# A change to a kernel

A Trainium2 kernel in Tile for eight cores. Each change is traced through the code before it is run; then its result is given, and at the end why.

## The inputs

From the reference program:

~~~python
kernel_name = 'mk_vit_tower_d1_tok_img768_r4_bc7ff5'
~~~

The reference program's inputs, by name, type and shape, before any split over the cores:

~~~text
x: bfloat16 [32, 3, 96, 96]
L0_tok_W: bfloat16 [192, 768]
L0_tok_b: bfloat16 [192]
L0_tok_ln_w: bfloat16 [192]
L0_tok_ln_b: bfloat16 [192]
L0_attn_ln_gamma: bfloat16 [192]
L0_attn_ln_beta: bfloat16 [192]
L0_attn_w_qkv: bfloat16 [2304, 192]
L0_attn_w_out: bfloat16 [192, 768]
L0_attn_b_out: bfloat16 [192]
L0_ffn_wr: bfloat16 [16, 192]
L0_ffn_w1: bfloat16 [16, 768, 192]
L0_ffn_b1: bfloat16 [16, 768]
L0_ffn_w2: bfloat16 [16, 192, 768]
L0_ffn_b2: bfloat16 [16, 192]
~~~

## The kernel

This version passes the check below.

~~~python
from contextlib import ExitStack
from concourse import bass, mybir
from concourse.masks import make_identity
F32 = mybir.dt.float32
BF = mybir.dt.bfloat16
HF = mybir.dt.float16
ALU = mybir.AluOpType
ACT = mybir.ActivationFunctionType
AX = mybir.AxisListType
GROUPS = [list(range(8))]
EIGHT = ("core_a", "core_b", "hbm")
EPS = 1e-5
def input_shard_spec():
    return {
        "x": (EIGHT, None, None, None),
        "L0_ffn_w1": (EIGHT, None, None),
        "L0_ffn_b1": (EIGHT, None),
        "L0_ffn_w2": (EIGHT, None, None),
    }
def kernel(tc, ins, outs):
    with ExitStack() as es:
        body(tc, ins, outs, es)
def body(tc, ins, outs, es):
    nc = tc.nc
    x, out = ins["x"], outs[0]
    V, S, G, T = nc.vector, nc.scalar, nc.gpsimd, nc.tensor
    pool = es.enter_context(tc.sbuf_pool(name="sb", bufs=1))
    psum = es.enter_context(tc.psum_pool(name="ps", bufs=7))
    psw = es.enter_context(tc.psum_pool(name="psw", bufs=1))
    es.enter_context(tc.manual_schedule())
    def sb(shape, dt, name):
        return pool.tile(shape, dt, name=name)
    def ps(name):
        return psum.tile([128, 512], F32, name=name, tag="ps")
    def psh(name, dt=HF):
        return psum.tile([128, 1024], dt, name=name, tag="ps")
    warm_in = sb([128, 256], HF, "warm_in")
    warm_out = psw.tile([128, 512], F32, name="warm_out")
    V.memset(warm_in[:], 0.0)
    def warm(k, n=256):
        for _ in range(k):
            T.matmul(warm_out[:, 0:n], warm_in[:, 0:128], warm_in[:, 0:n], start=True, stop=True)
    S.preload_act_table_set("natural_log_exp_and_others")
    xt = sb([72, 1536], BF, "xt")
    xflat = x[:, :, :, :].rearrange("n c (b r) w -> (n c b) (r w)", b=6)
    nc.sync.dma_start(out=xt[:], in_=xflat)
    wT = sb([128, 6, 192], BF, "wT")
    nc.sync.dma_start_transpose(out=wT[:], in_=ins["L0_tok_W"][:, :])
    ident = sb([128, 128], HF, "ident")
    make_identity(nc, ident[:])
    rows = sb([1, 192 + 224], BF, "rows")
    lnw = sb([72, 192], BF, "lnw")
    lnb = sb([72, 192], BF, "lnb")
    gb = sb([2, 192], BF, "gb")
    b1r = sb([12, 128], BF, "b1r")
    G.dma_start(out=rows[:, 0:192], in_=ins["L0_tok_b"][:].unsqueeze(0))
    G.dma_start(out=rows[:, 192:384], in_=ins["L0_attn_b_out"][:].unsqueeze(0))
    G.dma_start(out=lnw[:], in_=ins["L0_tok_ln_w"][:].partition_broadcast(72))
    G.dma_start(out=lnb[:], in_=ins["L0_tok_ln_b"][:].partition_broadcast(72))
    G.dma_start(out=gb[0:1, :], in_=ins["L0_attn_ln_gamma"][:].unsqueeze(0))
    G.dma_start(out=gb[1:2, :], in_=ins["L0_attn_ln_beta"][:].unsqueeze(0))
    G.dma_start(out=b1r[:], in_=ins["L0_ffn_b1"][:, :].flatten().rearrange("(p f) -> p f", p=12))
    wr = sb([16, 192], BF, "wr")
    woN = sb([128, 768], BF, "woN")
    woN2 = sb([64, 768], BF, "woN2")
    nc.sync.dma_start(out=wr[:], in_=ins["L0_ffn_wr"][:, :])
    nc.sync.dma_start(out=woN[:], in_=ins["L0_attn_w_out"][0:128, :])
    nc.sync.dma_start(out=woN2[:], in_=ins["L0_attn_w_out"][128:192, :])
    wqA = sb([128, 1, 2304], BF, "wqA")
    wqB = sb([128, 1, 2304], BF, "wqB")
    nc.sync.dma_start_transpose(out=wqA[:], in_=ins["L0_attn_w_qkv"][:, 0:128])
    nc.sync.dma_start_transpose(out=wqB[:], in_=ins["L0_attn_w_qkv"][:, 64:192])
    b2r = sb([16, 192], BF, "b2r")
    woT = sb([128, 6, 192], BF, "woT")
    nc.sync.dma_start_transpose(out=woT[:], in_=ins["L0_attn_w_out"][:, :])
    nc.sync.dma_start(out=b2r[:], in_=ins["L0_ffn_b2"][:, :])
    w1A = sb([128, 1, 1536], BF, "w1A")
    w1B = sb([128, 1, 1536], BF, "w1B")
    w1f = ins["L0_ffn_w1"][:, :, :].rearrange("e f d -> (e f) d")
    nc.sync.dma_start_transpose(out=w1A[:], in_=w1f[:, 0:128])
    nc.sync.dma_start_transpose(out=w1B[:], in_=w1f[:, 64:192])
    w2T = sb([128, 6, 384], BF, "w2T")
    nc.sync.dma_start_transpose(out=w2T[:], in_=ins["L0_ffn_w2"][:, :, :].rearrange("e d f -> (e d) f"))
    ones = sb([128, 128], HF, "ones")
    V.memset(ones[:], 1.0)
    epst = sb([72, 2], F32, "epst")
    V.memset(epst[:, 0:1], EPS)
    neg1 = sb([72, 1], F32, "neg1")
    V.memset(neg1[:], -1.0)
    V.memset(epst[:, 1:2], EPS * EPS)
    V.memset(rows[:, 384:416], 0.0)
    Vbd = sb([128, 4, 6, 2, 64], HF, "Vbd")
    P = [sb([128, 6, 2, 64], HF, f"P{a}") for a in range(2)]
    Q = sb([128, 6, 176], HF, "Q")
    K = sb([128, 6, 144], HF, "K")
    zT = sb([128, 2, 144], HF, "zT")
    V.memset(zT[0:64, 1, :], 0.0)
    V.memset(Q[:, :, 144:176], 0.0)
    V.memset(Vbd[:], 0.0)
    onesbd = sb([128, 2, 64], HF, "onesbd")
    V.memset(onesbd[:], 0.0)
    V.memset(onesbd[0:64, 0, :], 1.0)
    V.memset(onesbd[64:128, 1, :], 1.0)
    identf = sb([72, 72], F32, "identf")
    G.tensor_copy(identf[:], ident[:72, :72])
    for a in range(2):
        G.memset(P[a][:], 0.0)
    tri = sb([72, 72], HF, "tri")
    G.affine_select(out=tri[:], in_=ones[:72, :72], compare_op=ALU.is_gt, fill=0.0, base=0,
                    pattern=[[1, 72]], channel_multiplier=-1)
    iot = sb([72, 48], HF, "iot")
    G.iota(iot[:], pattern=[[1, 48]], base=-256, channel_multiplier=0, allow_small_or_imprecise_dtypes=True)
    send = [sb([128, 8, 2, 48], HF, f"send{l}") for l in range(2)]
    recv = [sb([128, 8, 2, 48], HF, f"recv{l}") for l in range(2)]
    for l in range(2):
        G.memset(send[l][0:64, :, 1, :], 0.0)
    xr = sb([72, 2, 6, 8, 16], BF, "xr")
    xT = sb([128, 2, 432], BF, "xT")
    identb = sb([72, 72], BF, "identb")
    V.tensor_copy(identb[:], ident[:72, :72])
    xv = xt[:].rearrange("p (h r w q) -> p h w r q", h=2, r=8, w=6, q=16)
    pts = []
    warm(10)
    for h in range(2):
        V.tensor_copy(xr[:, h], xv[:, h])
        pt = psh(f"xp{h}", BF)
        for w in range(6):
            c0 = ((w % 2) * 3 + w // 2) * 72
            T.transpose(pt[:, c0:c0 + 72], xr[:, h, w].rearrange("p r q -> p (r q)"), identb[:])
        pts.append(pt)
    for h in range(2):
        src = pts[h][:, 0:432].rearrange("p (k c b) -> p k c b", c=3, b=6)
        dst = xT[:, h, :].rearrange("p (k b c) -> p k c b", c=3, b=6)
        (V.tensor_copy if h == 0 else S.copy)(dst, src)
    wrs = sb([16, 2], F32, "wrs")
    wrc = sb([16, 192], F32, "wrc")
    V.reduce_sum(wrs[:, 0:1], wr[:], AX.X)
    V.tensor_scalar(wrs[:, 1:2], wrs[:, 0:1], 1.0 / 192, None, ALU.mult)
    V.tensor_scalar(wrc[:], wr[:], wrs[:, 1:2], None, ALU.subtract)
    warm(1)
    yp = [ps("yp0"), ps("yp1")]
    for g in range(2):
        T.matmul(yp[g][:72, 0:192], ones[0:1, :72], rows[:, 0:192], start=True, stop=False)
    for h in range(2):
        for g in range(2):
            for c in range(3):
                T.matmul(yp[g][:72, 0:192], xT[:, h, g * 216 + c:(g + 1) * 216:3], wT[:, c * 2 + h, :],
                         start=False, stop=(h == 1 and c == 2))
    pv = psh("pv", BF)
    T.transpose(pv[:, 0:2], gb[:, 0:128], identb[:2, :2])
    T.transpose(pv[:, 2:4], gb[:, 64:192], identb[:2, :2])
    T.transpose(pv[:, 4:16], b1r[:], identb[:12, :12])
    T.transpose(pv[:, 16:17], rows[:, 192:320], identb[:1, :1])
    T.transpose(pv[0:64, 18:19], rows[:, 320:384], identb[:1, :1])
    vec = sb([128, 20], F32, "vec")
    S.copy(vec[:, 0:17], pv[:, 0:17])
    S.copy(vec[0:64, 18:19], pv[0:64, 18:19])
    wp = ps("wp")
    T.transpose(wp[:, 0:16], wrc[:, 0:128], identf[:16, :16])
    T.transpose(wp[0:64, 16:32], wrc[:, 128:192], identf[:16, :16])
    wrT = sb([128, 2, 16], F32, "wrT")
    S.copy(wrT[:, 0, :], wp[:, 0:16])
    S.copy(wrT[0:64, 1, :], wp[0:64, 16:32])
    wrH = sb([128, 2, 2, 16], BF, "wrH")
    G.tensor_copy(wrH[:, 0, 0, :], wrT[:, 0, :])
    G.tensor_copy(wrH[0:64, 1, 0, :], wrT[0:64, 1, :])
    G.tensor_tensor(wrH[:, 0, 1, :], wrT[:, 0, :], wrH[:, 0, 0, :], ALU.subtract)
    G.tensor_tensor(wrH[0:64, 1, 1, :], wrT[0:64, 1, :], wrH[0:64, 1, 0, :], ALU.subtract)
    def stats(src, tag):
        st = sb([72, 6], F32, tag + "st")
        mv = sb([72, 2], F32, tag + "mv")
        V.bn_stats(st[:], src)
        V.bn_aggr(mv[:], st[:])
        return mv
    def rstd(mv, s1, k, tag):
        r = sb([72, 2], F32, tag + "rs")
        S.activation(r[:, 0:1], mv[:, 1:2], ACT.Ln, bias=epst[:, k:k + 1], scale=s1)
        S.activation(r[:, 1:2], r[:, 0:1], ACT.Exp, scale=-0.5)
        return r[:, 1:2]
    h0 = sb([72, 2, 192], F32, "h0")
    hw = sb([72, 2, 192], F32, "hw")
    z = sb([72, 2, 192], HF, "z")
    mv0 = [stats(yp[g][:72, 0:192], f"l0{g}") for g in range(2)]
    r0 = [rstd(mv0[g], 1.0, 0, f"l0{g}") for g in range(2)]
    for g in range(2):
        V.scalar_tensor_tensor(hw[:, g, :], yp[g][:72, 0:192], mv0[g][:, 0:1], lnw[:], ALU.subtract, ALU.mult)
    mv1, r1 = [], []
    for g in range(2):
        V.scalar_tensor_tensor(h0[:, g, :], hw[:, g, :], r0[g], lnb[:], ALU.mult, ALU.add)
        mv1.append(stats(h0[:, g, :], f"l1{g}"))
        r1.append(rstd(mv1[g], 1.0 + EPS, 1, f"l1{g}"))
    for g in range(2):
        V.tensor_scalar(z[:, g, :], h0[:, g, :], mv1[g][:, 0:1], r1[g], ALU.subtract, ALU.mult)
    hp = ps("hp")
    warm(4)
    pw = ps("pw")
    for t in range(6):
        o = pw[:, t * 32:(t + 1) * 32]
        T.matmul(o, woN[:, t * 128:(t + 1) * 128], wrH[:, 0].rearrange("p k e -> p (k e)"), start=True, stop=False)
        T.matmul(o, woN2[:, t * 128:(t + 1) * 128], wrH[0:64, 1].rearrange("p k e -> p (k e)"), start=False, stop=True)
    for g in range(2):
        T.transpose(hp[:, g * 72:(g + 1) * 72], h0[:, g, 0:128], identf[:])
        T.transpose(hp[0:64, 144 + g * 72:144 + (g + 1) * 72], h0[:, g, 128:192], identf[:])
        warm(3)
    wps = sb([128, 6, 2, 16], F32, "wps")
    S.copy(wps[:], pw[:, 0:192].rearrange("p (t k e) -> p t k e", t=6, k=2))
    woX = sb([128, 6, 224], BF, "woX")
    wpf = sb([128, 6, 16], F32, "wpf")
    G.tensor_tensor(wpf[:], wps[:, :, 0, :], wps[:, :, 1, :], ALU.add)
    G.tensor_copy(woX[:, :, 192:208], wpf[:])
    G.tensor_tensor(woX[:, :, 208:224], wpf[:], woX[:, :, 192:208], ALU.subtract)
    G.tensor_copy(woX[:, :, 0:192], woT[:])
    h0T = sb([128, 2, 144], F32, "h0T")
    zp = [psh("zp0"), psh("zp1")]
    for g in range(2):
        for s in range(2):
            T.transpose(zp[s][:, g * 72:(g + 1) * 72], z[:, g, s * 64:s * 64 + 128], ident[:72, :72])
        warm(3 if g == 0 else 2)
    for s in range(2):
        lo = 64 * s
        src = zp[s][lo:128, 0:144].rearrange("p (k n b) -> p k n b", n=4, b=6)
        dst = zT[lo:128, s, :].rearrange("p (n k b) -> p k n b", n=4, b=6)
        sc, bi = vec[lo:128, 2 * s:2 * s + 1], vec[lo:128, 2 * s + 1:2 * s + 2]
        if s == 0:
            V.tensor_scalar(dst, src, sc, bi, ALU.mult, ALU.add)
        else:
            S.activation(dst, src, ACT.Identity, scale=sc, bias=bi)
    wqs = [wqA[:, 0, :], wqB[:, 0, :]]
    for t0 in range(0, 6, 3):
        for which, dst in ((0, Q), (1, K)):
            pq = ps("pq")
            for t in range(3):
                c0 = which * 768 + (t0 + t) * 128
                for s in range(2):
                    T.matmul(pq[:, t * 144:(t + 1) * 144], wqs[s][:, c0:c0 + 128], zT[:, s, :], start=(s == 0), stop=(s == 1))
            src = pq[:, 0:432].rearrange("p (t c) -> p t c", t=3)
            if which == 0:
                S.copy(dst[:, t0:t0 + 3, 0:144], src)
            else:
                V.tensor_copy(dst[:, t0:t0 + 3, :], src)
    pvv = [None] * 4
    def vmm(n):
        pvv[n] = ps("pvv")
        for s in range(2):
            for hh in range(2):
                T.matmul(pvv[n][hh * 64:hh * 64 + 36, 0:384], zT[:, s, n * 36:n * 36 + 36],
                         wqs[s][:, 1536:2304].rearrange("c (t h d) -> c h t d", t=6, h=2)[:, hh],
                         start=(s == 0), stop=(s == 1))
    def vcopy(E, n, hh):
        r = slice(hh * 64, hh * 64 + 36)
        E(Vbd[r, n, :, hh, :], pvv[n][r, 0:384].rearrange("p (t d) -> p t d", t=6))
    vmm(0)
    Sp = [[ps(f"S{A}{hh}") for hh in range(2)] for A in range(2)]
    for A in range(2):
        for t in range(6):
            for a in range(2):
                for hh in range(2):
                    n = 2 * A + a
                    T.matmul(Sp[A][hh][a * 64:a * 64 + 64, t * 36:t * 36 + 36],
                             Q[hh * 64:hh * 64 + 64, t, n * 36:n * 36 + 64],
                             K[hh * 64:hh * 64 + 64, t, n * 36:n * 36 + 36], start=True, stop=True)
    vmm(1)
    vcopy(S.copy, 0, 0)
    vcopy(S.copy, 0, 1)
    S.activation(h0T[:, 0, :], hp[:, 0:144], ACT.Identity, bias=vec[:, 16:17])
    S.activation(h0T[0:64, 1, :], hp[0:64, 144:288], ACT.Identity, bias=vec[0:64, 18:19])
    mx = [sb([128, 2, 6], F32, f"mx{A}") for A in range(2)]
    E = [sb([128, 2, 6, 36], F32, f"E{A}") for A in range(2)]
    for A in range(2):
        sv = [Sp[A][hh][:, 0:216].rearrange("p (t s) -> p t s", t=6) for hh in range(2)]
        for hh in range(2):
            V.reduce_max(mx[A][:, hh, :], sv[hh], AX.X)
        for hh in range(2):
            V.tensor_tensor(E[A][:, hh], sv[hh], mx[A][:, hh, :].unsqueeze(2).to_broadcast([128, 6, 36]), ALU.subtract)
    vmm(2)
    vmm(3)
    vcopy(S.copy, 1, 0)
    OT = sb([128, 6, 2, 3, 4, 6], HF, "OT")
    PT = [sb([128, 6, 2, 36], HF, f"PTs{A}") for A in range(2)]
    rd = [sb([128, 432], F32, f"rd{A}") for A in range(2)]
    pt, po, pd = [None] * 2, [None] * 2, [None] * 2
    def expo(A):
        S.activation(P[A][:, :, :, 0:36].rearrange("p t h s -> p h t s"), E[A][:], ACT.Exp, scale=0.125)
    def ptr(A):
        pt[A] = psh(f"PT{A}")
        for t in range(6):
            T.transpose(pt[A][:, t * 128:(t + 1) * 128], P[A][:, t].rearrange("p h s -> p (h s)"), ident[:])
        S.copy(PT[A][:], pt[A][:, 0:768].rearrange("p (t a s) -> p t a s", t=6, a=2)[:, :, :, 0:36])
    def sums(A):
        pd[A] = ps(f"D{A}")
        T.matmul(pd[A][:, 0:432], onesbd[:].rearrange("p h d -> p (h d)"), PT[A][:].rearrange("p t a s -> p (t a s)"), start=True, stop=True)
    def recip(A):
        S.activation(rd[A][:], pd[A][:, 0:432], ACT.Ln)
        S.activation(rd[A][:], rd[A][:], ACT.Exp, scale=-1.0)
    def av(A):
        po[A] = ps(f"O{A}")
        for t in range(6):
            for a in range(2):
                T.matmul(po[A][:, t * 72 + a * 36: t * 72 + a * 36 + 36],
                         Vbd[:, 2 * A + a, t].rearrange("p h d -> p (h d)"), PT[A][:, t, a, :], start=True, stop=True)
    def ot(A):
        for a in range(2):
            o = po[A][:, 0:432].rearrange("p (t a k b) -> p t a k b", t=6, a=2, k=6)[:, :, a]
            d = rd[A][:].rearrange("p (t a k b) -> p t a k b", t=6, a=2, k=6)[:, :, a]
            V.tensor_tensor(OT[:, :, :, :, 2 * A + a, :].rearrange("p t g w b -> p t (g w) b"), o, d, ALU.mult)
    pj = [None] * 2
    expo(0)
    vcopy(S.copy, 1, 1)
    warm(2)
    ptr(0)
    expo(1)
    warm(2)
    sums(0)
    recip(0)
    ptr(1)
    for n in (2, 3):
        for hh in range(2):
            vcopy(V.tensor_copy, n, hh)
    av(0)
    ot(0)
    sums(1)
    recip(1)
    av(1)
    ot(1)
    pj = [ps("pj0"), ps("pj1")]
    for g in range(2):
        o = pj[g][:72, 0:224]
        T.matmul(o, ones[0:1, :72], rows[:, 192:416], start=True, stop=False)
        T.matmul(pj[g][:72, 192:208], h0T[:, 0, g * 72:(g + 1) * 72], wrT[:, 0, :], start=False, stop=False)
        T.matmul(pj[g][:72, 192:208], h0T[0:64, 1, g * 72:(g + 1) * 72], wrT[0:64, 1, :], start=False, stop=False)
    warm(4)
    for g in range(2):
        o = pj[g][:72, 0:224]
        for t in range(6):
            T.matmul(o, OT[:, t, g].rearrange("p w n b -> p (w n b)"), woX[:, t, :], start=False, stop=(t == 5))
    lg = sb([72, 2, 16], F32, "lg")
    lgm = sb([72, 2, 16], F32, "lgm")
    m8 = sb([72, 2, 8], F32, "m8")
    M = sb([72, 2, 16], HF, "M")
    h1 = sb([72, 2, 192], F32, "h1")
    xb = sb([72, 2, 192], HF, "xb")
    nmu = sb([72, 2], F32, "nmu")
    nb = sb([72, 2], F32, "nb")
    ex = sb([72, 2, 16], F32, "ex")
    ssum = sb([72, 2], F32, "ssum")
    pp = ps("pp")
    pos = sb([72, 2, 16], HF, "pos")
    def lg_(g):
        V.reduce_sum(lg[:, g, :], pj[g][:72, 192:224].rearrange("p (k e) -> p e k", k=2), AX.X)
    def h1_(g):
        V.tensor_tensor(h1[:, g, :], h0[:, g, :], pj[g][:72, 0:192], ALU.add)
    def mask_(g):
        V.tensor_scalar(M[:, g, :], lg[:, g, :], m8[:, g, 1:2], None, ALU.is_ge)
    st2 = [sb([72, 6], F32, f"st2{g}") for g in range(2)]
    mv2 = [sb([72, 2], F32, f"mv2{g}") for g in range(2)]
    r2 = [None] * 2
    def norm_(g):
        G.tensor_tensor(nmu[:, g:g + 1], mv2[g][:, 0:1], neg1[:], ALU.mult)
        G.tensor_tensor(lgm[:, g, :], lg[:, g, :], m8[:, g, 0:1].to_broadcast([72, 16]), ALU.subtract)
        r2[g] = rstd(mv2[g], 1.0, 0, f"l2{g}")
        S.activation(nb[:, g:g + 1], nmu[:, g:g + 1], ACT.Identity, scale=r2[g])
        S.activation(xb[:, g, :], h1[:, g, :], ACT.Identity, scale=r2[g], bias=nb[:, g:g + 1])
    lg_(0)
    h1_(0)
    V.max(m8[:, 0, :], lg[:, 0, :])
    V.bn_stats(st2[0][:], h1[:, 0, :])
    mask_(0)
    V.bn_aggr(mv2[0][:], st2[0][:])
    norm_(0)
    T.matmul(pp[:72, 0:16], tri[:], M[:, 0, :], start=True, stop=True)
    T.matmul(pp[:72, 16:32], ones[:72, :72], M[:, 0, :], start=True, stop=False)
    warm(3)
    h1_(1)
    lg_(1)
    V.bn_stats(st2[1][:], h1[:, 1, :])
    V.max(m8[:, 1, :], lg[:, 1, :])
    V.bn_aggr(mv2[1][:], st2[1][:])
    mask_(1)
    norm_(1)
    for g in range(2):
        S.activation(ex[:, g, :], lgm[:, g, :], ACT.Exp, scale=r2[g], accum_out=ssum[:, g:g + 1])
    T.matmul(pp[:72, 16:32], tri[:], M[:, 1, :], start=False, stop=True)
    warm(6)
    V.scalar_tensor_tensor(pos[:], M[:], -256.0, pp[:72, 0:32].rearrange("p (g e) -> p g e", g=2), ALU.mult, ALU.add)
    OH = sb([72, 2, 2, 3, 8, 16], HF, "OH")
    def onehot(E, g, l):
        a = pos[:, g, :].rearrange("p (j l) -> p l j", l=2)[:, l].unsqueeze(1).unsqueeze(3).to_broadcast([72, 3, 8, 16])
        b = iot[:].rearrange("p (t q) -> p t q", t=3).unsqueeze(2).to_broadcast([72, 3, 8, 16])
        E.tensor_tensor(OH[:, g, l], a, b, ALU.is_equal)
    for l in range(2):
        for g in range(2):
            onehot(V, g, l)
    base = sb([72, 2, 192], F32, "base")
    pd_ = []
    for l in range(2):
        for s in range(2):
            pg = ps("pg")
            pd_.append(pg)
            for g in range(2):
                T.matmul(pg[:, 0:384], xb[:, g, s * 64:s * 64 + 128], OH[:, g, l].rearrange("p t j q -> p j t q"),
                         start=(g == 0), stop=(g == 1))
            lo = 64 * s
            src = pg[lo:128, 0:384].rearrange("p (j c) -> p j c", j=8)
            if (l, s) == (0, 0):
                S.copy(send[l][lo:128, :, s, :], src)
                S.preload_act_table(ACT.Gelu)
            else:
                V.tensor_copy(send[l][lo:128, :, s, :], src)
    with tc.collective(replica_groups=GROUPS, shared_outs=[recv[0][:], recv[1][:]], sems=2) as cc:
        ns = []
        for l in range(2):
            ns.append(cc.remote_dma_broadcast_einops(
                recv[l][:].rearrange("p r s c -> p r (s c)"), send[l][:].rearrange("p r s c -> p r (s c)"),
                remote_sem=cc.sems[l], rearrange="R P S F -> S P R F"))
        for l in range(2):
            cc.wait_inc(cc.sems[l], ns[l], acquire=[recv[l][:]])
    warm(8)
    gate = sb([72, 2, 16], HF, "gate")
    V.reciprocal(ssum[:], ssum[:])
    for g in range(2):
        V.scalar_tensor_tensor(gate[:, g, :], ex[:, g, :], ssum[:, g:g + 1], M[:, g, :], ALU.mult, ALU.mult)
    OG = sb([72, 2, 2, 3, 8, 16], HF, "OG")
    for g in range(2):
        for l in range(2):
            a = gate[:, g, :].rearrange("p (j l) -> p l j", l=2)[:, l].unsqueeze(1).unsqueeze(3).to_broadcast([72, 3, 8, 16])
            V.tensor_tensor(OG[:, g, l], OH[:, g, l], a, ALU.mult)
    G.tensor_tensor(base[:], h1[:], xb[:], ALU.add)
    pgt = [psh("pgt0"), psh("pgt1")]
    GT = sb([128, 2, 6, 72], HF, "GT")
    gT = sb([16, 144], HF, "gT")
    def gate_transposes():
        for g in range(2):
            for q in range(6):
                l, t = divmod(q, 3)
                T.transpose(pgt[g][:, q * 72:(q + 1) * 72], OG[:, g, l, t].rearrange("p j q -> p (j q)"), ident[:72, :72])
            T.transpose(pgt[g][:16, 432:504], gate[:, g, :], ident[:72, :72])
            E = S.copy if g == 0 else V.tensor_copy
            E(GT[:, g].rearrange("p q c -> p (q c)"), pgt[g][:, 0:432])
            E(gT[:, g * 72:(g + 1) * 72], pgt[g][:16, 432:504])
    back = [sb([128, 3, 192], BF, f"back{l}") for l in range(2)]
    ysend = [sb([128, 3, 192], BF, f"ysend{l}") for l in range(2)]
    hid = sb([128, 2, 6, 3, 8, 16], BF, "hid")
    w1s = [w1A, w1B]
    def ffn1(l, m):
        ph = ps("ph")
        f0 = l * 768 + m * 128
        for s in range(2):
            T.matmul(ph[:, 0:384], w1s[s][:, 0, f0:f0 + 128], recv[l][:, :, s, :], start=(s == 0), stop=(s == 1))
        S.activation(hid[:, l, m].rearrange("p t r q -> p r t q"), ph[:, 0:384].rearrange("p (r t q) -> p r t q", r=8, t=3),
                     ACT.Gelu, bias=vec[:, 4 + l * 6 + m:5 + l * 6 + m])
    def ffn2(l, t):
        py = ps("py")
        for m in range(6):
            T.matmul(py[:, 0:192], hid[:, l, m, t].rearrange("p r q -> p (r q)"), w2T[:, m, l * 192:(l + 1) * 192],
                     start=(m == 0), stop=(m == 5))
        V.tensor_copy(ysend[l][:, t, :], py[:, 0:192])
    for m in range(6):
        ffn1(0, m)
    for m in range(6):
        ffn1(1, m)
        if m % 2 == 1:
            ffn2(0, m // 2)
    for t in range(3):
        ffn2(1, t)
    gate_transposes()
    with tc.collective(replica_groups=GROUPS, shared_outs=[back[0][:], back[1][:]], sems=2) as cc:
        ns = []
        for l in range(2):
            ns.append(cc.remote_dma_broadcast_einops(
                back[l][:].rearrange("p t d -> p (t d)"), ysend[l][:].rearrange("p t d -> p (t d)"),
                remote_sem=cc.sems[l], rearrange="R (S p) f -> S (R p) f", sizes=dict(p=16)))
        for l in range(2):
            cc.wait_inc(cc.sems[l], ns[l], acquire=[back[l][:]])
    pc = [ps("pc0"), ps("pc1")]
    for g in range(2):
        T.matmul(pc[g][:72, 0:192], gT[:, g * 72:(g + 1) * 72], b2r[:], start=True, stop=False)
    for l in range(2):
        for g in range(2):
            for t in range(3):
                T.matmul(pc[g][:72, 0:192], GT[:, g, l * 3 + t, :], back[l][:, t, :], start=False, stop=(l == 1 and t == 2))
    fin = sb([72, 2, 192], BF, "fin")
    for g in range(2):
        V.tensor_tensor(fin[:, g, :], base[:, g, :], pc[g][:72, 0:192], ALU.add)
    every = sb([72, 8, 384], BF, "every")
    with tc.collective(replica_groups=GROUPS, shared_outs=[every[:]], sems=1) as cc:
        n = cc.remote_dma_broadcast_einops(every[:], fin[:].rearrange("p g d -> p (g d)"), remote_sem=cc.sems[0], repeat="R p f -> S p R f")
        cc.wait_inc(cc.sems[0], n, acquire=[every[:]])
    o = out[:, :, :].rearrange("(r n) (b w g) d -> w (n b) r (g d)", r=8, b=6, w=3)
    for w in range(3):
        nc.sync.dma_start(out=o[w], in_=every[w * 24:(w + 1) * 24])
~~~

## The check

Each version is built for the chip and then run in the instruction-level simulator with its race detector on. The run must end, and the outputs must be finite and agree with the reference within bounds. A version can fail by a data race, a semaphore race, a deadlock, NaN or inf, wrong values, a read of memory that it has not written, or a refusal by the build. The simulator fills memory that was never written with NaN and refuses most reads of bytes that still belong to an earlier tile. Tile gives a tile its slot at its first write; tiles of one tag take their slots in the order in which the code first writes them, while other ready work may be reordered; a deadlock over slots is found when the kernel is built. The race detector takes semaphore waits and drains, with what follows from them, as order. Queue order serves between TensorE's matmuls and transposes, except in the row-tile case below; on another engine it does not order a compute instruction's write after an earlier compute instruction's read, whatever the distance. It also counts as data races, when nothing orders them, two engines on one PSUM bank and 32-partition quadrant, reads included; two matmuls from different row tiles of one tiling mode into one bank and quadrant; and two Pool instructions in which different Q7 cores both read or both write the same 16 partitions, the cores being counted from each operand's start partition. A wait on an engine's compute instruction covers its earlier compute instructions. Most reads of SBUF or PSUM bytes last written under another tensor's name are refused, padding included.

## Change 1, to the kernel above

~~~diff
--- before.py
+++ after.py
@@ -13,9 +13,6 @@
 def input_shard_spec():
     return {
         "x": (EIGHT, None, None, None),
-        "L0_ffn_w1": (EIGHT, None, None),
-        "L0_ffn_b1": (EIGHT, None),
-        "L0_ffn_w2": (EIGHT, None, None),
     }
 def kernel(tc, ins, outs):
     with ExitStack() as es:
@@ -59,7 +56,9 @@
     G.dma_start(out=lnb[:], in_=ins["L0_tok_ln_b"][:].partition_broadcast(72))
     G.dma_start(out=gb[0:1, :], in_=ins["L0_attn_ln_gamma"][:].unsqueeze(0))
     G.dma_start(out=gb[1:2, :], in_=ins["L0_attn_ln_beta"][:].unsqueeze(0))
-    G.dma_start(out=b1r[:], in_=ins["L0_ffn_b1"][:, :].flatten().rearrange("(p f) -> p f", p=12))
+    gpid = G.partition_id()
+    b1f = ins["L0_ffn_b1"][:, :].flatten().rearrange("(p f) -> p f", f=128)
+    G.dma_start(out=b1r[:], in_=b1f[bass.ds(gpid * 12, 12), :])
     wr = sb([16, 192], BF, "wr")
     woN = sb([128, 768], BF, "woN")
     woN2 = sb([64, 768], BF, "woN2")
@@ -77,10 +76,12 @@
     w1A = sb([128, 1, 1536], BF, "w1A")
     w1B = sb([128, 1, 1536], BF, "w1B")
     w1f = ins["L0_ffn_w1"][:, :, :].rearrange("e f d -> (e f) d")
-    nc.sync.dma_start_transpose(out=w1A[:], in_=w1f[:, 0:128])
-    nc.sync.dma_start_transpose(out=w1B[:], in_=w1f[:, 64:192])
+    w2f = ins["L0_ffn_w2"][:, :, :].rearrange("e d f -> (e d) f")
+    pid = nc.sync.partition_id()
+    nc.sync.dma_start_transpose(out=w1A[:], in_=w1f[bass.ds(pid * 1536, 1536), 0:128])
+    nc.sync.dma_start_transpose(out=w1B[:], in_=w1f[bass.ds(pid * 1536, 1536), 64:192])
     w2T = sb([128, 6, 384], BF, "w2T")
-    nc.sync.dma_start_transpose(out=w2T[:], in_=ins["L0_ffn_w2"][:, :, :].rearrange("e d f -> (e d) f"))
+    nc.sync.dma_start_transpose(out=w2T[:], in_=w2f[bass.ds(pid * 384, 384), :])
     ones = sb([128, 128], HF, "ones")
     V.memset(ones[:], 1.0)
     epst = sb([72, 2], F32, "epst")
@@ -381,6 +382,8 @@
         S.activation(ex[:, g, :], lgm[:, g, :], ACT.Exp, scale=r2[g], accum_out=ssum[:, g:g + 1])
     T.matmul(pp[:72, 16:32], tri[:], M[:, 1, :], start=False, stop=True)
     warm(6)
+    T.matmul(pp[:1, 32:48], ones[:72, 0:1], M[:, 0, :], start=True, stop=False)
+    T.matmul(pp[:1, 32:48], ones[:72, 0:1], M[:, 1, :], start=False, stop=True)
     V.scalar_tensor_tensor(pos[:], M[:], -256.0, pp[:72, 0:32].rearrange("p (g e) -> p g e", g=2), ALU.mult, ALU.add)
     OH = sb([72, 2, 2, 3, 8, 16], HF, "OH")
     def onehot(E, g, l):
@@ -419,6 +422,13 @@
     V.reciprocal(ssum[:], ssum[:])
     for g in range(2):
         V.scalar_tensor_tensor(gate[:, g, :], ex[:, g, :], ssum[:, g:g + 1], M[:, g, :], ALU.mult, ALU.mult)
+    cnt = sb([1, 2], F32, "cnt")
+    cnti = sb([1, 1], mybir.dt.int32, "cnti")
+    gov = sb([72, 2, 16], F32, "gov")
+    V.reduce_max(cnt[:, 0:1], pp[:1, 32:48], AX.X)
+    V.tensor_copy(cnti[:], cnt[:, 0:1])
+    V.tensor_scalar(gov[:], pos[:], float(48 - 256), None, ALU.is_ge)
+    V.tensor_tensor(gov[:], gov[:], gate[:], ALU.mult)
     OG = sb([72, 2, 2, 3, 8, 16], HF, "OG")
     for g in range(2):
         for l in range(2):
@@ -471,6 +481,9 @@
                 remote_sem=cc.sems[l], rearrange="R (S p) f -> S (R p) f", sizes=dict(p=16)))
         for l in range(2):
             cc.wait_inc(cc.sems[l], ns[l], acquire=[back[l][:]])
+    over = nc.values_load(cnti[0:1, 0:1], min_val=0, max_val=144)
+    with tc.If(over > 48):
+        overflow(tc, ins, locals())
     pc = [ps("pc0"), ps("pc1")]
     for g in range(2):
         T.matmul(pc[g][:72, 0:192], gT[:, g * 72:(g + 1) * 72], b2r[:], start=True, stop=False)
@@ -488,3 +501,57 @@
     o = out[:, :, :].rearrange("(r n) (b w g) d -> w (n b) r (g d)", r=8, b=6, w=3)
     for w in range(3):
         nc.sync.dma_start(out=o[w], in_=every[w * 24:(w + 1) * 24])
+def overflow(tc, ins, L):
+    nc = tc.nc
+    V, S, T = nc.vector, nc.scalar, nc.tensor
+    sb, ps, psh, ident, xb, gov, base = (L[k] for k in ("sb", "ps", "psh", "ident", "xb", "gov", "base"))
+    xo = sb([128, 2, 144], HF, "xo")
+    px = [psh("px0"), psh("px1")]
+    for g in range(2):
+        T.transpose(px[0][:, g * 72:(g + 1) * 72], xb[:, g, 0:128], ident[:72, :72])
+        T.transpose(px[1][0:64, g * 72:(g + 1) * 72], xb[:, g, 128:192], ident[:72, :72])
+    V.tensor_copy(xo[:, 0, :], px[0][:, 0:144])
+    V.tensor_copy(xo[0:64, 1, :], px[1][0:64, 0:144])
+    n1 = sb([128, 6, 192], BF, "n1")
+    n1h = sb([128, 6, 192], HF, "n1h")
+    n2 = sb([96, 2, 768], BF, "n2")
+    n2h = sb([96, 2, 768], HF, "n2h")
+    nb1 = sb([6, 128], BF, "nb1")
+    nb1h = sb([6, 128], HF, "nb1h")
+    b1c = sb([128, 6], F32, "b1c")
+    f1 = sb([128, 2, 768], BF, "f1")
+    f2 = sb([128, 6, 192], BF, "f2")
+    ho = sb([128, 6, 144], BF, "ho")
+    yo = sb([72, 2, 192], F32, "yo")
+    for e in range(16):
+        nc.sync.dma_start(out=n1[:], in_=ins["L0_ffn_w1"][e, :, :].rearrange("(m p) d -> p m d", p=128))
+        nc.sync.dma_start(out=n2[:], in_=ins["L0_ffn_w2"][e, :, :].rearrange("(s p) f -> p s f", p=96))
+        nc.sync.dma_start(out=nb1[:], in_=ins["L0_ffn_b1"][e, :].rearrange("(m p) -> m p", p=128))
+        V.tensor_copy(n1h[:], n1[:])
+        V.tensor_copy(n2h[:], n2[:])
+        V.tensor_copy(nb1h[:], nb1[:])
+        p0, p1 = psh("p0"), psh("p1")
+        for m in range(6):
+            T.transpose(p0[:, m * 128:(m + 1) * 128], n1h[:, m, 0:128], ident[:])
+            T.transpose(p1[0:64, m * 128:(m + 1) * 128], n1h[:, m, 128:192], ident[:])
+        V.tensor_copy(f1[:, 0, :], p0[:, 0:768])
+        V.tensor_copy(f1[0:64, 1, :], p1[0:64, 0:768])
+        pb = psh("pb")
+        T.transpose(pb[:, 0:6], nb1h[:], ident[:6, :6])
+        V.tensor_copy(b1c[:], pb[:, 0:6])
+        for h in range(2):
+            p2 = psh("p2")
+            for m in range(6):
+                T.transpose(p2[:, m * 96:(m + 1) * 96], n2h[:, h, m * 128:(m + 1) * 128], ident[:96, :96])
+            V.tensor_copy(f2[:, :, h * 96:(h + 1) * 96], p2[:, 0:576].rearrange("p (m d) -> p m d", m=6))
+        for m in range(6):
+            ph = ps("pho")
+            T.matmul(ph[:, 0:144], f1[:, 0, m * 128:(m + 1) * 128], xo[:, 0, :], start=True, stop=False)
+            T.matmul(ph[:, 0:144], f1[0:64, 1, m * 128:(m + 1) * 128], xo[0:64, 1, :], start=False, stop=True)
+            S.activation(ho[:, m, :], ph[:, 0:144], ACT.Gelu, bias=b1c[:, m:m + 1])
+        for g in range(2):
+            py = ps("pyo")
+            for m in range(6):
+                T.matmul(py[:72, 0:192], ho[:, m, g * 72:(g + 1) * 72], f2[:, m, :], start=(m == 0), stop=(m == 5))
+            V.tensor_scalar(yo[:, g, :], py[:72, 0:192], gov[:, g, e:e + 1], None, ALU.mult)
+            V.tensor_tensor(base[:, g, :], base[:, g, :], yo[:, g, :], ALU.add)
~~~

### Trace

1. The hunks in order.
 - `input_shard_spec`: `L0_ffn_w1`, `L0_ffn_b1` and `L0_ffn_w2` become whole inputs on every core.
 - `b1r` load: Pool DMA at the register row offset `gpid * 12`.
 - `w1A`, `w1B`, `w2T` loads: transposing SP DMAs at `pid * 1536` and `pid * 384`.
 - Two TensorE matmuls into `pp[:1, 32:48]` (tag "ps").
 - New SBUF tiles `cnt`, `cnti`, `gov`, with four VectorE operations. `pp` now has a late reader.
 - `values_load` of `cnti`, `tc.If(over > 48)`, and a call to `overflow` ahead of `pc`.
 - `overflow`: new SBUF tiles, "ps" tiles, SP loads for 16 experts, and an update of `base`.

2. Do the register slices pick the same bytes as the shards did? The constants give 16 experts, 768 hidden columns and width 192. `w1f` has 16*768 = 12288 rows. Core 0 takes 0..1535, core 3 takes 4608..6143, core 7 takes 10752..12287, which are two experts each. `w2f` has 16*192 = 3072 rows; core 7 takes 2688..3071. `b1f` has 12288/128 = 96 rows; core 7 takes 84..95. All ends are exact, so nothing runs out of bounds. The shapes [1536,128], [384,768] and [12,128] equal the earlier ones. The match rests on the partition id being the shard index and the rank R of the collectives. The groups are `list(range(8))`, which fits; the code behind `partition_id` is not printed.

3. Are the register-offset DMAs legal for their queues? `pid` is from `nc.sync.partition_id()` and is used by SP DMAs. `gpid` is from `G.partition_id()` and is used by a Pool DMA, so no engine uses another's register. The Trainium skill's DMA page asks of a transpose that it be issued from SP or ACT, write SBUF, have a 2-byte dtype and a partition dimension that is a multiple of 16. BF16, SBUF, and 1536 or 384 source rows meet these. The page does not forbid a register start on the DRAM side; the builder's handling is not printed. All transposes stay on SP, so no second transposing stream appears.

4. Do the count matmuls damage `pp`? Columns 0:16 and 16:32 are complete before them, the latter with `start=False, stop=True`. The new first one has `start=True`. By the Trainium skill's PSUM page this clears the bits of the bank over the written quadrant, not the data. No later matmul accumulates into 0:32, so the values survive for `pos`. The second adds on columns 32:48, whose bits the first has set. The operands are `ones[:72, 0:1]` and `M[:, g, :]`, K=72, both HF and written. The result is the per-expert total on partition 0. Both matmuls precede the `pos` read in program order, and Tile makes the VectorE read wait for the TensorE writes to that bank.

5. Does the late `reduce_max` of `pp` starve the seven "ps" slots? At the dispatch the live tiles are at most `pj0`, `pj1`, `pp` and four `pg`, seven in all. `pj0` and `pj1` are released by `h1_` and `lg_`, before the `pg` copies. In a strict rotation the first `ph` takes the `pj0` slot, the next `pj1`, the third `pp`. In such a rotation that third one would wait for `reduce_max`, which stands on VectorE before every `ysend` copy and needs only `pp`. The VectorE operations before it need `ex` and `ssum`, which do not depend on the FFN. No cycle closes.

6. Are the new VectorE operands legal and written? `reduce_max` reads `pp[:1, 32:48]`, exactly the 16 elements written, with one PSUM input. `cnt[:, 0:1]` is then written and converted to int32 in `cnti`; column 1 of `cnt` is never read. `gov` reads `pos`, fully written. In `gov = gov * gate` the output has the same pattern as its first input. These reads after writes on VectorE need a semaphore by the Trainium skill, and Tile generates it from the tracked tiles.

7. Is the mask right? A selected token of rank 0 has `pos` = -256, rank 47 has -209, and rank 48 has -208. The threshold is -208, so ranks 48 and above are marked. The one-hot covers -256..-209, so the two sets are disjoint. An unselected token has `pos` >= 0 and is marked too, but its `gate` is zero through `M`. A total of 48 means highest rank 47, so `over > 48` is the right test. Counts are at most 144, matching `max_val=144`; all are exact in HF.

8. Is the branch taken on the drawn inputs? Each core has 144 tokens with 2 of 16 experts, mean 18 per expert. The version before the change drops anything past rank 47 and passes, which suggests no important drop, though it does not prove that none occurs. Both sides must therefore hold.

9. Would the taken branch give right values? `xo` holds `xb` transposed: partitions 0..127 in slot 0 and 0..63 in slot 1; the upper half of slot 1 is unwritten, but only `xo[0:64, 1, :]` is read. The same holds for `f1`. Input and output of each transpose are HF, and 6*128 columns of 2 bytes are 1536 bytes, inside a bank. `n2` row s*96+p goes to `f2` columns h*96.., which is the order of the output dimension. `pyo` contracts six blocks of 128 hidden values. Its gate is `gov[:, g, e]`. The `b2` term is absent, but `gT` with `b2r` still adds it for every selected token. The sum is correct.

10. Does the branch upset slots or ordering? Every "ps" tile in `overflow` is copied or consumed within it: at most `px0`, `px1`, then `p0`, `p1`, `pb`, `p2` and the rotating `pho`, `pyo`. `pgt0` and `pgt1` are released by copies issued before the `If`. `pc` is written first after it. Tile schedules an `If` as one unit, so these do not interleave. SBUF growth is about 20 KiB on roughly 110, far below 208. `base` is written earlier on Pool, updated by VectorE and read by VectorE for `fin`; Tile tracks that tile.

11. Can the condition hang some cores? Different cores may branch differently, yet `overflow` contains no collective. The `every` collective stands after the `If` on all cores, so each core sends its part. `cnti` is complete well before `values_load`. How Tile joins semaphores after an untaken branch is not printed.

12. Are the names in `overflow` bound? `sb`, `ps`, `psh`, `ident`, `xb`, `gov`, `base` are all locals of `body` by then. `ACT`, `ALU`, `BF`, `HF` and `F32` are module names, and `bass` is imported. Gelu is the table preloaded before the FFN, and nothing after needs another set.

13. Weighing: no certain fault was found. The riskiest new accesses are the register-offset transposes, whose slices end exactly at row 12288 and 3072, and the `If` under manual scheduling. The remaining doubt is a build refusal of one of these, then an id that differs from the shard order. The `pp` hold closes at `V.reduce_max(cnt[:, 0:1], pp[:1, 32:48], AX.X)`. The forecast is a pass.

Verdict before the run: it passes the check (chance of passing: 75 in 100).

### Result

The version passed the check.

## Why change 1 passed

A near version deadlocked:

~~~text
concourse.bass_interp.DeadlockException: Deadlock detected!
Tile px0_840 (needed by I-838, BassTileConditionalBlock from kernel.py::492) is waiting for a slot of tag 'ps' of pool 'ps' (bufs=7); only 2 of that tag's slots are held (by pc0_808, pc1_809), but this control-flow block can't start until as many are free as its body uses.
If the tiles on a line above must be live at the same time, raise bufs= for their tag or give some of them another tag.
Core 0, ins I-2188, InstTensorTensor from kernel.py::496 deadlocked waiting for instruction I-2177, InstTensorTensor from kernel.py::557 to complete in instruction I-2188
[cut]
~~~

From that version to this one:

~~~diff
--- before.py
+++ after.py
@@ -482,4 +482,7 @@
         for l in range(2):
             cc.wait_inc(cc.sems[l], ns[l], acquire=[back[l][:]])
+    over = nc.values_load(cnti[0:1, 0:1], min_val=0, max_val=144)
+    with tc.If(over > 48):
+        overflow(tc, ins, locals())
     pc = [ps("pc0"), ps("pc1")]
     for g in range(2):
@@ -489,7 +492,4 @@
             for t in range(3):
                 T.matmul(pc[g][:72, 0:192], GT[:, g, l * 3 + t, :], back[l][:, t, :], start=False, stop=(l == 1 and t == 2))
-    over = nc.values_load(cnti[0:1, 0:1], min_val=0, max_val=144)
-    with tc.If(over > 48):
-        overflow(tc, ins, locals())
     fin = sb([72, 2, 192], BF, "fin")
     for g in range(2):
~~~

The easiest place to break was the slot supply for the conditional block. The message of the near version states the rule: the control-flow block "can't start until as many are free as its body uses".

Tag `ps` has `bufs=7`. In the near version the `If` stood after the matmuls into `pc[g]` and before `V.tensor_tensor(fin[:, g, :], base[:, g, :], pc[g][:72, 0:192], ALU.add)`. So `pc0_808` and `pc1_809` held two slots across the block. Five were left, and the message says that this was too few for `px0_840` and the body. The add at `fin` also reads `base`, which the block updates with `V.tensor_tensor(base[:, g, :], base[:, g, :], yo[:, g, :], ALU.add)`. The block waited for `pc` to be released, the release waited for the add, and the add waited for the block: I-2188 on I-2177.

In the passing version `with tc.If(over > 48):` precedes `pc = [ps("pc0"), ps("pc1")]`. Tile gives a slot at the first write, so `pc` holds nothing yet. `pp` has its last reader in `V.reduce_max(cnt[:, 0:1], pp[:1, 32:48], AX.X)`, `py` in the `ysend` copy, and `pgt` in the `GT` and `gT` copies. None of these waits for the block, so all seven slots can come free.

On a chip. No chip run of this version is shown, and a pass in the simulator leaves that open.

The trace in hindsight. The forecast was right. Step 10 decided it, with "`pc` is written first after it" and the `pgt` copies before the `If`. It counted tiles live in the body, but did not state that the block needs its slots free before it starts. Step 5 had closed the late hold on `pp`.



Steps 2, 3 and 11 rested on unprinted builder and branch code. The pass settles for the simulator that the register-offset loads build and give the right shards, and that the `If` ends with its semaphores in order on the path that the run took. It does not show whether the branch body was entered, so the values computed in step 9 stay not run as far as is printed.

To carry over. When a Tile `If` whose body writes tiles of a shared tag is added, list the tiles of that tag that are written before it and read after it; above all, check whether that later reader also needs something the block writes or, as here under `tc.manual_schedule()`, is kept behind the block on its engine, since, as the message puts it, the block "can't start until as many are free as its body uses".
